# A change to a kernel

A Trainium2 kernel in Tile. Each change is traced through the code before it is run; then its result is given, and at the end why.

## The inputs

The reference program's inputs, by name, type and shape:

~~~text
L0_attn_x: float32 [8, 512, 128]
L0_attn_W_q: float32 [128, 128]
L0_attn_b_q: float32 [128]
L0_attn_W_k: float32 [128, 128]
L0_attn_b_k: float32 [128]
L0_attn_W_v: float32 [128, 128]
L0_attn_b_v: float32 [128]
L0_attn_W_o: float32 [128, 128]
L0_attn_b_o: float32 [128]
L0_attn_rel_k_table: float32 [5, 8]
L0_attn_rel_v_table: float32 [5, 8]
L0_ffn_Wqkv: float32 [6, 128, 3072]
L0_ffn_q_scale: float32 [6, 64]
L0_ffn_k_scale: float32 [6, 64]
L0_ffn_Wo: float32 [6, 1024, 128]
L0_ffn_ln_g: float32 [6, 128]
L0_ffn_ln_b: float32 [6, 128]
L0_ffn_W1: float32 [6, 128, 682]
L0_ffn_b1: float32 [6, 682]
L0_ffn_W2: float32 [6, 341, 128]
L0_ffn_b2: float32 [6, 128]
~~~

## The kernel

This version passes the check below. Parts that the changes do not touch are left out, as marked.

~~~python
import math
from contextlib import ExitStack
import numpy as np
import concourse.bass as bass
import concourse.tile as tile
from concourse import mybir
from concourse._compat import with_exitstack
from concourse.masks import make_identity
F32 = mybir.dt.float32
F32R = mybir.dt.float32r
BF16 = mybir.dt.bfloat16
I32 = mybir.dt.int32
AF = mybir.ActivationFunctionType
ALU = mybir.AluOpType
AX = mybir.AxisListType
PSUM = bass.MemoryType.PSUM
P = 128
B, S, E = 8, 512, 128
NT = S // P
NEG = -1.0e30
AH, AD = 16, 8
INV = 1.0 / math.sqrt(AD)
DEPTH = 6
H, D = 16, 64
INNER = H * D
W = 32
AHEAD_B = 600
AHEAD_F = 0
NW = P // W
QK_SCALE = 8.0
DFF = int(E * 4 * 2 / 3)
FCH = [(c, min(P, DFF - c)) for c in range(0, DFF, P)]
LN_EPS = 1e-5
RSQRT = float(0x5F3759DF)
def rsqrt(nc, y, x, t):
    nc.vector.tensor_scalar(y.bitcast(I32), x.bitcast(I32), -0.5, RSQRT, ALU.mult, ALU.add)
    for _ in range(3):
        nc.vector.tensor_mul(t, x, y)
        nc.vector.scalar_tensor_tensor(t, t, -0.5, y, ALU.mult, ALU.mult)
        nc.vector.scalar_tensor_tensor(y, t, 1.5, y, ALU.add, ALU.mult)
@with_exitstack
def kernel_body(ctx: ExitStack, tc: tile.TileContext, i: dict, out: bass.AP):
    nc = tc.nc
    const = ctx.enter_context(tc.tile_pool(name="const", bufs=1))
    state = ctx.enter_context(tc.tile_pool(name="state", bufs=1))
    ident = const.tile([P, P], F32, name="ident")
    make_identity(nc, ident)
    ident_b = const.tile([P, P], BF16, name="ident_b")
    nc.vector.tensor_copy(ident_b, ident)
    xt = state.tile([P, B, S + 1], F32, name="xt")
    nc.vector.memset(xt[:, :, 0:1], 0.0)
    rel_attention(tc, i, ident, ident_b, xt, out)
    local_layers(tc, i, ident, ident_b, xt, out)
@with_exitstack
def rel_attention(ctx: ExitStack, tc, i, ident, ident_b, xt, out):
    nc = tc.nc
    cp = ctx.enter_context(tc.tile_pool(name="a_const", bufs=1))
    p2 = ctx.enter_context(tc.tile_pool(name="a_p2", bufs=2))
    p4 = ctx.enter_context(tc.tile_pool(name="a_p4", bufs=4))
    p8 = ctx.enter_context(tc.tile_pool(name="a_p8", bufs=8))
    ps_s = ctx.enter_context(tc.tile_pool(name="a_s", bufs=2, space=PSUM))
    ps_t = ctx.enter_context(tc.tile_pool(name="a_t", bufs=3, space=PSUM))
    ps_o = ctx.enter_context(tc.tile_pool(name="a_o", bufs=1, space=PSUM))
    masks = []
    for n in ("a_mask", "a_maskT"):
        f = p2.tile([P, P + 1], F32, name="a_mask_f")
        nc.sync.dma_start(out=f, in_=i[n])
        m = cp.tile([P, P + 1], BF16, name=n)
        nc.vector.tensor_copy(m, f)
        masks.append(m)
    mask, maskT = masks
    first = cp.tile([P, 1], F32, name="a_first")
    nc.sync.dma_start(out=first, in_=i["a_first"])
    wqkv = cp.tile([P, 3, E], F32, name="a_wqkv")
    for n, w in enumerate(("W_q", "W_k", "W_v")):
        nc.sync.dma_start(out=wqkv[:, n, :], in_=i[w])
    wo = cp.tile([P, E], F32, name="a_wo")
    nc.sync.dma_start(out=wo, in_=i["W_o"])
    bias = {}
    for name, src, rel in (
        ("q", "b_q", None),
        ("k0", "b_k", ("rel_k", 0)),
        ("k1", "b_k", ("rel_k", 1)),
        ("k2", "b_k", ("rel_k", 2)),
        ("v0", "b_v", ("rel_v", 0)),
        ("v1", "b_v", ("rel_v", 1)),
        ("v2", "b_v", ("rel_v", 2)),
        ("o", "b_o", None),
    ):
        t = cp.tile([P, E], F32, name=f"a_bias_{name}")
        nc.sync.dma_start(out=t, in_=i[src].partition_broadcast(P))
        if rel is not None:
            r = cp.tile([P, AD], F32, name=f"a_rel_{name}")
            nc.sync.dma_start(out=r, in_=i[rel[0]][rel[1]].partition_broadcast(P))
            t3 = t.rearrange("p (h d) -> p h d", d=AD)
            nc.vector.tensor_add(t3, t3, r.unsqueeze(1).to_broadcast([P, AH, AD]))
        bias[name] = t
    vpads = []
    for n in range(2):
        v = cp.tile([P, NT, AH, 32], F32, name=f"a_v{n}")
        nc.gpsimd.memset(v, 0.0)
        nc.gpsimd.memset(v[:, :, :, AD : AD + 1], 1.0)
        vpads.append(v)
    qs, ks = [], []
    for n in range(2 * NT):
        t = cp.tile([P, AH, 32], F32, name=f"a_qs{n}")
        nc.gpsimd.memset(t, 0.0)
        qs.append(t)
    for n in range(2):
        t = cp.tile([P, AH, 32], F32, name=f"a_ks{n}")
        nc.gpsimd.memset(t, 0.0)
        nc.gpsimd.memset(t[:, :, 3 * AD : 3 * AD + 2], 1.0)
        ks.append(t)
    def heads(t):
        return t.rearrange("p (h d) -> p h d", d=AD)
    def wide(t):
        return t.unsqueeze(2).to_broadcast([P, AH, AD])
    def twice(t):
        return heads(t).unsqueeze(2).to_broadcast([P, AH, 2, AD])
    def turn(src, dst, t):
        tr = ps_t.tile([P, 4, P], F32, name="a_turn_ps", tag="t")
        for g in range(4):
            nc.tensor.transpose(
                tr[:, g, :], src[:, 4 * g : 4 * g + 4, :].rearrange("p h r -> p (h r)"), ident
            )
        nc.scalar.copy(dst[:, :, t * P : (t + 1) * P], tr)
    def prepare(b):
        st = {"own": [], "v": [], "b": b}
        x = st["x"] = p2.tile([P, NT, E], F32, name="a_x")
        nc.sync.dma_start(out=x, in_=i["x"][b].rearrange("(t p) e -> p t e", p=P))
        bn = p2.tile([P, NT, 6], F32, name="a_bn")
        mv = p2.tile([P, NT, 2], F32, name="a_mv")
# ... lines 133 to 135 left out
        var = p2.tile([P, NT], F32, name="a_var")
        nc.vector.tensor_scalar_add(var, mv[:, :, 1], LN_EPS)
        rstd = p2.tile([P, NT], F32, name="a_rstd")
        rsqrt(nc, rstd, var, p2.tile([P, NT], F32, name="a_rt"))
        tr = ps_t.tile([P, S], F32, name="a_xn_ps", tag="t")
        for t in range(NT):
            xn = p2.tile([P, E], F32, name="a_xn")
            nc.vector.tensor_scalar(
                xn, x[:, t, :], mv[:, t, 0:1], rstd[:, t : t + 1], ALU.subtract, ALU.mult
            )
            nc.tensor.transpose(tr[:, t * P : (t + 1) * P], xn, ident)
        nc.scalar.copy(xt[:, b, 1 : S + 1], tr)
        nc.gpsimd.tensor_add(x, x, bias["o"].unsqueeze(1).to_broadcast([P, NT, E]))
        st["qT"] = p2.tile([P, 4, S], F32R, name="a_qT")
        st["kT"] = p2.tile([P, 4, S], F32R, name="a_kT")
        vs = vpads[b % 2]
        for t in range(NT):
            ps = ps_t.tile([P, 3, E], F32, name="a_tok_ps", tag="t")
            nc.tensor.matmul(
                ps.rearrange("p a e -> p (a e)"),
                lhsT=xt[:, b, 1 + t * P : 1 + (t + 1) * P],
                rhs=wqkv.rearrange("p a e -> p (a e)"),
                start=True,
                stop=True,
            )
            q = p2.tile([P, E], F32, name="a_q")
            k0 = p2.tile([P, E], F32, name="a_k0")
            k2 = p2.tile([P, E], F32, name="a_k2")
            v2 = p8.tile([P, E], F32, name="a_v2")
            nc.vector.tensor_add(q, ps[:, 0, :], bias["q"])
            nc.vector.tensor_add(k0, ps[:, 1, :], bias["k0"])
            nc.vector.tensor_add(k2, ps[:, 1, :], bias["k2"])
            nc.vector.tensor_add(v2, ps[:, 2, :], bias["v2"])
            nc.vector.tensor_add(vs[:, t, :, 0:AD], heads(ps[:, 2, :]), heads(bias["v0"]))
            ps1 = ps_t.tile([P, 2, E], F32, name="a_tok1_ps", tag="t")
            nc.tensor.matmul(
                ps1.rearrange("p a e -> p (a e)"),
                lhsT=xt[:, b, t * P : (t + 1) * P],
                rhs=wqkv[:, 1:3, :].rearrange("p a e -> p (a e)"),
                start=True,
                stop=True,
            )
            k1 = p2.tile([P, E], F32, name="a_k1")
            v1 = p8.tile([P, E], F32, name="a_v1")
            nc.vector.tensor_add(k1, ps1[:, 0, :], bias["k1"])
            nc.vector.tensor_add(v1, ps1[:, 1, :], bias["v1"])
            st["v"].append((v1, v2))
            qr, kr = qs[(b % 2) * NT + t], ks[t % 2]
            hi = qr[:, :, 0 : 2 * AD].rearrange("p h (a d) -> p h a d", a=2)
            nc.scalar.copy(hi.bitcast(F32R), twice(q))
            nc.vector.tensor_sub(
                qr[:, :, 2 * AD : 3 * AD].bitcast(F32R), heads(q), qr[:, :, 0:AD]
            )
            hi = kr[:, :, 0 : 4 * AD].rearrange("p h (a d) -> p h a d", a=4)[:, :, 0:3:2, :]
            nc.scalar.copy(hi.bitcast(F32R), twice(k0))
            nc.vector.tensor_sub(kr[:, :, AD : 2 * AD].bitcast(F32R), heads(k0), kr[:, :, 0:AD])
            turn(qr, st["qT"], t)
            turn(kr, st["kT"], t)
            s = p8.tile([P, 2, AH], F32, name="a_s")
            nc.gpsimd.tensor_mul(k1, k1, q)
            nc.gpsimd.tensor_mul(k2, k2, q)
            nc.vector.tensor_reduce(s[:, 0, :], heads(k1), AX.X, ALU.add)
            nc.vector.tensor_reduce(s[:, 1, :], heads(k2), AX.X, ALU.add)
            if t == 0:
                nc.vector.tensor_scalar_add(s[:, 0, :], s[:, 0, :], first)
            st["own"].append(s)
        return st
    def maxima(st):
        b = st["b"]
        st["qmT"] = p2.tile([P, 4, S], F32R, name="a_qmT")
        for t in range(NT):
            n_keys = (t + 1) * P
            k0 = max(t * P - 1, 0)
            mx = p2.tile([P, AH], F32, name="a_mx")
            for g in range(4):
                for j in range(0, 4, 2):
                    sc = ps_s.tile([P, 2, S], F32, name="a_sc_ps")
                    for a in range(2):
                        r = 32 * (j + a)
                        nc.tensor.matmul(
                            sc[:, a, :n_keys],
                            lhsT=st["qT"][r : r + 3 * AD, g, t * P : (t + 1) * P],
                            rhs=st["kT"][r : r + 3 * AD, g, :n_keys],
                            start=True,
                            stop=False,
                            skip_group_check=True,
                        )
                        nc.tensor.matmul(
                            sc[:, a, k0:n_keys],
                            lhsT=ident_b,
                            rhs=mask[:, P + 1 - (n_keys - k0) :],
                            start=False,
                            stop=True,
                            skip_group_check=True,
                        )
                    h = 4 * g + j
                    nc.vector.reduce_max(mx[:, h : h + 2], sc[:, :, :n_keys], axis=AX.X)
            s, qr = st["own"][t], qs[(b % 2) * NT + t]
            nc.vector.tensor_max(mx, mx, s[:, 0, :])
            nc.vector.tensor_max(mx, mx, s[:, 1, :])
            nm = p2.tile([P, AH], F32, name="a_nm")
            nc.vector.tensor_scalar_mul(nm, mx, -1.0)
            hi = qr[:, :, 3 * AD]
            nc.vector.tensor_copy(hi.bitcast(F32R), nm)
            nc.vector.tensor_sub(qr[:, :, 3 * AD + 1].bitcast(F32R), nm, hi)
            turn(qr, st["qmT"], t)
            nc.vector.tensor_add(s, s, nm.unsqueeze(1).to_broadcast([P, 2, AH]))
            nc.scalar.activation(s, s, AF.Exp, scale=INV)
    def values(st):
        vs = vpads[st["b"] % 2]
        st["o"] = p2.tile([P, 4, S], F32, name="a_ou")
        later = []
        for g in range(4):
            o = ps_o.tile([P, S], F32, name="a_o_ps")
            for c in range(NT):
                n = S - c * P
                prs = []
                for j in range(4):
                    r = slice(32 * j, 32 * j + 3 * AD + 2)
                    ps = ps_t.tile([P, S], F32, name="a_st_ps", tag="t")
                    nc.tensor.matmul(
                        ps[:, :n],
                        lhsT=st["kT"][r, g, c * P : (c + 1) * P],
                        rhs=st["qmT"][r, g, c * P :],
                        start=True,
                        stop=False,
                        skip_group_check=True,
                    )
                    m = min(n, P + 1)
                    nc.tensor.matmul(
                        ps[:, :m],
                        lhsT=ident_b,
                        rhs=maskT[:, :m],
                        start=False,
                        stop=True,
                        skip_group_check=True,
                    )
                    pr = p8.tile([P, S], F32, name="a_p")
                    nc.scalar.activation(pr[:, :n], ps[:, :n], AF.Exp, scale=INV)
                    prs.append(pr)
                later.append((g, c, n, prs, o))
                if len(later) > 1:
                    product(st, vs, *later.pop(0))
        for step in later:
            product(st, vs, *step)
    def product(st, vs, g, c, n, prs, o):
        for j, pr in enumerate(prs):
            nc.tensor.matmul(
                o[32 * j : 32 * j + 32, c * P :],
                lhsT=vs[:, c, 4 * g + j, :],
                rhs=pr[:, :n],
                start=(c == 0),
                stop=(c == NT - 1),
                skip_group_check=True,
            )
        if c == NT - 1:
            nc.vector.tensor_copy(st["o"][:, g, :], o)
    def join(st, t):
        s, (v1, v2) = st["own"][t], st["v"][t]
        tr = ps_t.tile([P, 4, P], F32, name="a_ou_ps", tag="t")
        for g in range(4):
            nc.tensor.transpose(tr[:, g, :], st["o"][:, g, t * P : (t + 1) * P], ident)
        got = tr.rearrange("p g (h d) -> p (g h) d", d=32)
        rs = p2.tile([P, AH], F32, name="a_rs")
        nc.vector.tensor_add(rs, s[:, 0, :], s[:, 1, :])
        nc.vector.tensor_add(rs, rs, got[:, :, AD])
        nc.vector.reciprocal(rs, rs)
        nc.gpsimd.tensor_mul(heads(v1), heads(v1), wide(s[:, 0, :]))
        nc.gpsimd.tensor_mul(heads(v2), heads(v2), wide(s[:, 1, :]))
        nc.gpsimd.tensor_add(v1, v1, v2)
        o = p2.tile([P, E], F32, name="a_o")
        nc.vector.tensor_add(heads(o), got[:, :, 0:AD], heads(v1))
        nc.vector.tensor_mul(heads(o), heads(o), wide(rs))
        tr = ps_t.tile([P, P], F32, name="a_oT_ps", tag="t")
        nc.tensor.transpose(tr, o, ident)
        oT = p2.tile([P, P], F32, name="a_oT")
        nc.scalar.copy(oT, tr)
        y = ps_t.tile([P, E], F32, name="a_y_ps", tag="t")
        nc.tensor.matmul(y, lhsT=oT, rhs=wo, start=True, stop=True)
        at = st["x"][:, t, :]
        nc.vector.tensor_add(at, at, y)
        if t == NT - 1:
            nc.sync.dma_start(
                out=out[st["b"]].rearrange("(t p) e -> p t e", p=P), in_=st["x"]
            )
    st = prepare(0)
    for b in range(B):
        maxima(st)
        after = prepare(b + 1) if b + 1 < B else None
        values(st)
        for t in range(NT):
            join(st, t)
        st = after
@with_exitstack
def local_layers(ctx: ExitStack, tc, i, ident, ident_b, xt, out):
    nc = tc.nc
    cp = ctx.enter_context(tc.tile_pool(name="b_const", bufs=1))
    wp = ctx.enter_context(tc.tile_pool(name="b_w", bufs=2))
    w1p = ctx.enter_context(tc.tile_pool(name="b_w1", bufs=1))
    p1 = ctx.enter_context(tc.tile_pool(name="b_p1", bufs=1))
    p2 = ctx.enter_context(tc.tile_pool(name="b_p2", bufs=2))
    p3 = ctx.enter_context(tc.tile_pool(name="b_p3", bufs=3))
    vp = ctx.enter_context(tc.tile_pool(name="b_vw", bufs=10))
    ps_qk = ctx.enter_context(tc.tile_pool(name="b_qk", bufs=2, space=PSUM))
    ps_sc = ctx.enter_context(tc.tile_pool(name="b_sc", bufs=2, space=PSUM))
    ps_x = ctx.enter_context(tc.tile_pool(name="b_x", bufs=4, space=PSUM))
    mask_f = p1.tile([P, 2, NW, 2 * W], F32, name="mask_f", tag="fsq")
    nc.sync.dma_start(out=mask_f, in_=i["b_mask"])
    masks = cp.tile([P, 2, NW, 2 * W], BF16, name="masks")
    nc.vector.tensor_copy(masks, mask_f)
    ones = cp.tile([P, P], F32, name="ones")
    nc.vector.memset(ones, 1.0)
    mean_w = cp.tile([P, P], F32, name="mean_w")
    nc.vector.memset(mean_w, 1.0 / E)
    last = {}
    def in_turn(step):
        ins = step.ins
        if "any" in last:
            tc.add_manual_dep(
                ins,
                last["any"].name,
                mybir.DependencyInfo(mybir.DependencyClass.NoSync, mybir.DependencyReason.DATA),
                reason="one table at a time",
            )
        last["any"] = ins
    def split(hi, lo, x, lo_engine=None):
        nc.scalar.copy(hi, x)
        (lo_engine or nc.vector).tensor_sub(lo, x, hi.bitcast(F32))
    def product(ps, lhs, rhs):
        (ah, al), (bh, bl) = lhs, rhs
        nc.tensor.matmul(ps, lhsT=ah, rhs=bh, start=True, stop=False)
        nc.tensor.matmul(ps, lhsT=ah, rhs=bl, start=False, stop=False)
        nc.tensor.matmul(ps, lhsT=al, rhs=bh, start=False, stop=True)
    def load(l):
        w = {}
        raw = wp.tile([P, 2 * DFF], F32, name="w1", bufs=1)
        nc.sync.dma_start(out=raw, in_=i["W1"][l])
        w["1"] = [wp.tile([P, 2 * DFF], F32R, name=f"w1_{k}", bufs=1) for k in ("hi", "lo")]
        split(*w["1"], raw)
        w["2"] = wp.tile([P, len(FCH), E], F32, name="w2", bufs=1)
        for n, (c, m) in enumerate(FCH):
            nc.sync.dma_start(out=w["2"][:m, n, :], in_=i["W2"][l, c : c + m, :])
        w["g"] = wp.tile([P, 3], F32, name="wg")
        for n, k in enumerate(("ln_g", "ln_b", "b2")):
            nc.sync.dma_start(out=w["g"][:, n : n + 1], in_=i[k][l].unsqueeze(1))
        w["b1"] = wp.tile([P, 2, len(FCH)], F32, name="wb1")
# ... lines 382 to 388 left out
    def load_tables(l):
        sc = wp.tile([P, 4, D], F32, name="wsc", bufs=1)
# ... lines 391 to 394 left out
        rot = wp.tile([P, 4, NT, D], F32, name="wrot")
# ... lines 396 to 401 left out
    def load_projection(l, n):
        halves = []
        for c in (2 * n, 2 * n + 1):
            raw = wp.tile([P, 512], F32, name="wqk_raw")
            nc.sync.dma_start(out=raw, in_=i["Wqk"][l, c])
            hi = w1p.tile([P, 512], F32R, name=f"wqk_hi{c}")
            lo = w1p.tile([P, 512], F32R, name=f"wqk_lo{c}")
            split(hi, lo, raw)
            halves.append((hi, lo))
        return halves
    def load_values(l):
        wv = p1.tile([P, INNER], F32, name="wv_raw")
        nc.sync.dma_start(out=wv, in_=i["Wv"][l])
        wo = p1.tile([P, H // 2, E], F32, name="wo_raw")
        nc.sync.dma_start(out=wo, in_=i["Wo"][l].rearrange("(c p) e -> p c e", p=P))
        wvT = p3.tile([P, H // 2, P], F32, name="wvT", tag="wide")
        for c in range(2):
            tr = ps_x.tile([P, 4, P], F32, name="wvT_ps", tag="x")
# ... lines 420 to 424 left out
        hi = w1p.tile([P, 4, 4, E], F32R, name="wvo_hi")
        lo = w1p.tile([P, 4, 4, E], F32R, name="wvo_lo")
# ... lines 427 to 429 left out
        for p in range(2):
            r = slice(D * p, D * p + D)
            for g in range(2):
                ps = ps_x.tile([P, 4, P], F32, name="wvo_ps", tag="x")
# ... lines 434 to 442 left out
                if (p, g) != (0, 0):
                    yield
    def shift_copy(dst, b, engine):
        engine(dst[0 : E // 2, :], xt[0 : E // 2, b, 1 : S + 1])
        engine(dst[E // 2 : E, :], xt[E // 2 : E, b, 0:S])
    def shifted(b):
        hi = p2.tile([P, S], F32R, name="xs_hi")
        lo = p2.tile([P, S], F32R, name="xs_lo")
        shift_copy(hi, b, nc.scalar.copy)
        for r, c in ((slice(0, E // 2), slice(1, S + 1)), (slice(E // 2, E), slice(0, S))):
            nc.vector.tensor_sub(lo[r, :], xt[r, b, c], hi[r, :].bitcast(F32))
        return hi, lo
    def halves(xs, t):
        return [x[:, t * P : (t + 1) * P] for x in xs]
    def project(n, part):
        l, b, t = tiles[n]
        if part == 0:
            ready[n] = {"ss": p2.tile([P, 2, H], F32, name="ss")}
        xs, w, ss = streams[l, b], projections[l, part], ready[n]["ss"]
        cos, sin = (
            tables[l][:, 2 * part + m, t, :].rearrange("p (a d) -> p a d", a=2) for m in range(2)
        )
        def wide(x):
            return x.unsqueeze(1).to_broadcast([P, H, D // 2])
        q = p2.tile([P, H, 2, D // 2], F32, name="q", bufs=4)
        v = p3.tile([P, H, 2, D // 2], F32, name="rot", tag="wide")
        sq = p2.tile([P, 2, H, D // 2], F32, name="sq")
        for a in range(2):
            ps = ps_qk.tile([P, H, D // 2], F32, name="qk_ps")
            product(ps.rearrange("p h d -> p (h d)"), halves(xs, t), w[a])
            nc.vector.tensor_mul(q[:, :, a], ps, wide(cos[:, a, :]))
            nc.vector.tensor_mul(v[:, :, 1 - a], ps, wide(sin[:, 1 - a, :]))
            with tc.high_priority(offset=AHEAD_B):
                nc.scalar.activation(sq[:, a], ps, AF.Square)
        nc.gpsimd.tensor_add(q, q, v)
        nc.vector.tensor_reduce(
            ss[:, part, :], sq.rearrange("p a h d -> p h a d"), AX.XY, ALU.add
        )
        ready[n][part] = q.rearrange("p h a d -> p h (a d)")
        if part == 0:
            return
        nc.vector.tensor_scalar_max(ss, ss, 1e-24)
        r = p2.tile([P, 2, H], F32, name="rn")
        rsqrt(nc, r, ss, p2.tile([P, 2, H], F32, name="rn_t"))
        for m in range(2):
            q = ready[n][m]
            nc.gpsimd.tensor_mul(q, q, r[:, m, :].unsqueeze(2).to_broadcast([P, H, D]))
    def key_tile():
        return p2.tile([P, H // 2, W + P], F32, name="kT", bufs=3)
    def turn_q(n):
        turned[n] = {"q": p2.tile([P, H // 2, P], F32, name="qT")}
        turn(ready[n][0], [(turned[n]["q"], slice(0, P))])
    def turn_k(n):
        t = tiles[n][2]
        kT = keyed.pop(n, None)
        if kT is None:
            kT = key_tile()
            nc.vector.memset(kT[:, :, 0:W], 0.0)
        to = [(kT[:, :, W : W + P], slice(0, P))]
        if t + 1 < NT:
            keyed[n + 1] = key_tile()
            to.append((keyed[n + 1][:, :, 0:W], slice(P - W, P)))
        turn(ready.pop(n)[1], to)
        turned[n]["k"] = kT
    def turn(q, dst):
        for c in range(2):
            tr = ps_x.tile([P, 4, P], F32, name="qkT_ps", tag="x")
            for m in range(4):
                hp = 4 * c + m
                nc.tensor.transpose(
                    tr[:, m, :], q[:, 2 * hp : 2 * hp + 2, :].rearrange("p h d -> p (h d)"), ident
                )
            with tc.high_priority(offset=AHEAD_B):
                for to, of in dst:
                    nc.scalar.copy(to[:, 4 * c : 4 * c + 4, :], tr[:, :, of])
    def scores(n, p):
        t = tiles[n][2]
        if p == 0:
            probs[n] = {
                "pr": p2.tile([P, 2, 2, NW, 2 * W], F32, name="pr"),
                "mx": p2.tile([P, 2, 2, NW], F32, name="mx"),
                "sm": p2.tile([P, 2 * 2 * NW], F32, name="sm"),
            }
        pr, mx, sm = (probs[n][k] for k in ("pr", "mx", "sm"))
        qT, kT = turned[n]["q"], turned[n]["k"]
        mask = masks[:, 0 if t == 0 else 1].rearrange("p w k -> p (w k)")
        ps = ps_sc.tile([P, 2, NW, 2 * W], F32, name="sc_ps")
# ... lines 530 to 568 left out
        pT = p2.tile([P, 2, 2, NW, 2, W], F32, name="pT")
# ... lines 570 to 573 left out
    def values(n, js):
        l, b, t = tiles[n]
        if js[0] == 0:
            valued[n] = [vp.tile([P, 2, 2, E], F32, name="vw") for _ in range(NW)]
        for j in js:
            ps = ps_x.tile([P, 512], F32, name="v_ps", tag="x")
            product(ps, halves(streams[l, b], t), joint[l][j])
            v = p3.tile([P, 512], F32, name="v")
            with tc.high_priority(offset=AHEAD_B):
                nc.scalar.copy(v, ps)
            for w in range(NW):
                nc.sync.dma_start(
                    out=valued[n][w][32 * j : 32 * j + 32].rearrange("p a g e -> p (a g e)"),
                    in_=v[W * w : W * w + W, :],
                )
    def attend(n):
        t, pT = tiles[n][2], probs.pop(n)
        y = ps_x.tile([P, E], F32, name="y_ps", tag="x")
# ... lines 592 to 605 left out
        ys = p2.tile([P, E], F32, name="ys")
# ... lines 607 to 609 left out
    def add(n):
        l, b, t = tiles[n]
        yT = ps_x.tile([P, P], F32, name="yT_ps", tag="x")
        nc.tensor.transpose(yT, attended.pop(n), ident)
        at = xt[:, b, 1 + t * P : 1 + (t + 1) * P]
        nc.vector.tensor_add(at, at, yT)
    def feed_forward(l, b, w):
        yield
        xs = p1.tile([P, S], F32, name="fx")
        shift_copy(xs, b, nc.vector.tensor_copy)
        mean = ps_x.tile([P, S], F32, name="mean_ps", tag="x")
# ... lines 621 to 624 left out
        sq = p1.tile([P, S], F32, name="fsq")
        nc.scalar.activation(sq, xs, AF.Square)
        var = ps_x.tile([P, NT], F32, name="var_ps", tag="x")
# ... lines 628 to 635 left out
        ve = p1.tile([P, NT], F32, name="ve")
        nc.vector.tensor_scalar_add(ve, var, LN_EPS)
        rstd = p1.tile([P, NT], F32, name="rstd")
        rsqrt(nc, rstd, ve, p1.tile([P, NT], F32, name="rstd_t"))
# ... lines 640 to 642 left out
        dg = p1.tile([P, NT, P], F32, name="dg", tag="fsq")
# ... lines 644 to 648 left out
        wide = ps_x.tile([P, S], F32, name="rstd_ps", tag="x")
# ... lines 650 to 656 left out
        hi = p1.tile([P, S], F32R, name="fx_hi")
        lo = p1.tile([P, S], F32R, name="fx_lo")
# ... lines 659 to 662 left out
        for n, (c, m) in enumerate(FCH):
            gate = ps_x.tile([P, S], F32, name="gate_ps", tag="x")
# ... lines 665 to 667 left out
        for n, (c, m) in enumerate(FCH):
            h = p3.tile([P, S], F32, name="h")
# ... lines 670 to 676 left out
        for n, (c, m) in enumerate(FCH):
            h = hidden[n]
            val = ps_x.tile([P, S], F32, name="val_ps", tag="x")
# ... lines 680 to 686 left out
        y = ps_x.tile([P, S], F32, name="f_ps", tag="x")
# ... lines 688 to 695 left out
        at = xt[:, b, 1 : S + 1]
# ... lines 697 to 699 left out
    def finish(b):
        res = p1.tile([P, NT, E], F32, name="res", tag="fsq")
        rows = out[b].rearrange("(t p) e -> p t e", p=P)
        nc.sync.dma_start(out=res, in_=rows)
        tr = ps_x.tile([P, NT, P], F32, name="fin_ps", tag="x")
        for t in range(NT):
            nc.tensor.transpose(tr[:, t, :], xt[:, b, 1 + t * P : 1 + (t + 1) * P], ident)
        nc.vector.tensor_add(res, res, tr)
        nc.sync.dma_start(out=rows, in_=res)
# ... lines 709 to 712 left out
    def have(n):
        return 0 <= n < len(tiles)
    with tc.manual_schedule(engines={nc.tensor.engine}):
# ... lines 716 to 718 left out
        for n in range(-2, len(tiles) + 2):
# ... lines 720 to 731 left out
            def step_on():
                with tc.high_priority(offset=AHEAD_F):
                    for x in steps + making:
                        next(x, None)
            def projection(part):
                if have(n + 2):
                    project(n + 2, part)
                    if new_layer is not None:
                        projections[new_layer, part] = load_projection(new_layer, part)
            def if_any(m, step, *args):
                if have(m):
                    step(m, *args)
# ... lines 744 to 774 left out
    scale = base[None, :] ** ((pos - S // 2) / (W // 2)).astype(np.float64)[:, None]
# ... lines 776 to 793 left out
def kernel(**inputs):
# ... lines 795 to 799 left out
    qT = np.arange(P + 1)[None, :]
# ... lines 801 to 814 left out
    wqkv = given["L0_ffn_Wqkv"]
# ... lines 816 to 821 left out
    feeds, args = {}, {}
    for n, a in arrays.items():
        feeds[f"in_{n}"] = a
        args[n] = nc.dram_tensor(
            f"in_{n}", a.shape, mybir.dt.from_np(a.dtype), kind="ExternalInput"
        ).ap()
    out = nc.dram_tensor("out_0", (B, S, E), F32, kind="ExternalOutput").ap()
# ... lines 829 to 833 left out
~~~

## The check

Each version is built for the chip and then run in the instruction-level simulator with its race detector on. The run must end, and the outputs must be finite and agree with the reference within bounds. A version can fail by a data race, a semaphore race, a deadlock, NaN or inf, wrong values, a read of memory that it has not written, or a refusal by the build. The simulator fills memory that was never written with NaN and refuses most reads of bytes that still belong to an earlier tile. Tile gives a tile its slot at its first write; tiles of one tag take their slots in the order in which the code first writes them, while other ready work may be reordered; a deadlock over slots is found when the kernel is built. The race detector takes semaphore waits and drains, with what follows from them, as order. Queue order serves between TensorE's matmuls and transposes, except in the row-tile case below; on another engine it does not order a compute instruction's write after an earlier compute instruction's read, whatever the distance. It also counts as data races, when nothing orders them, two engines on one PSUM bank and 32-partition quadrant, reads included; two matmuls from different row tiles of one tiling mode into one bank and quadrant; and two Pool instructions in which different Q7 cores both read or both write the same 16 partitions, the cores being counted from each operand's start partition. A wait on an engine's compute instruction covers its earlier compute instructions. Most reads of SBUF or PSUM bytes last written under another tensor's name are refused, padding included.

## Change 1, to the kernel above

~~~diff
--- before.py
+++ after.py
@@ -56,26 +56,29 @@
     nc = tc.nc
     cp = ctx.enter_context(tc.tile_pool(name="a_const", bufs=1))
     p2 = ctx.enter_context(tc.tile_pool(name="a_p2", bufs=2))
+    p3 = ctx.enter_context(tc.tile_pool(name="a_p3", bufs=3))
     p4 = ctx.enter_context(tc.tile_pool(name="a_p4", bufs=4))
-    p8 = ctx.enter_context(tc.tile_pool(name="a_p8", bufs=8))
-    ps_s = ctx.enter_context(tc.tile_pool(name="a_s", bufs=2, space=PSUM))
-    ps_t = ctx.enter_context(tc.tile_pool(name="a_t", bufs=3, space=PSUM))
+    p6 = ctx.enter_context(tc.tile_pool(name="a_p6", bufs=6))
+    p9 = ctx.enter_context(tc.tile_pool(name="a_p9", bufs=9))
+    ps_s = ctx.enter_context(tc.tile_pool(name="a_s", bufs=3, space=PSUM))
+    ps_e = ctx.enter_context(tc.tile_pool(name="a_e", bufs=2, space=PSUM))
+    ps_t = ctx.enter_context(tc.tile_pool(name="a_t", bufs=2, space=PSUM))
     ps_o = ctx.enter_context(tc.tile_pool(name="a_o", bufs=1, space=PSUM))
-    masks = []
-    for n in ("a_mask", "a_maskT"):
-        f = p2.tile([P, P + 1], F32, name="a_mask_f")
-        nc.sync.dma_start(out=f, in_=i[n])
-        m = cp.tile([P, P + 1], BF16, name=n)
-        nc.vector.tensor_copy(m, f)
-        masks.append(m)
-    mask, maskT = masks
-    first = cp.tile([P, 1], F32, name="a_first")
-    nc.sync.dma_start(out=first, in_=i["a_first"])
+    work = {}
+    def rows(x, b):
+        return x[b].rearrange("(t p) e -> p t e", p=P)
+    def fetch(b):
+        x = p2.tile([P, NT, E], F32, name="a_x", bufs=1)
+        nc.sync.dma_start(out=x, in_=rows(i["x"], b))
+        work[b] = {"x": x, "own": [], "v": [], "kv": [], "q": [], "mx": {}, "p": {}}
+    def fetch_again(b):
+        x = work[b]["x"] = p2.tile([P, NT, E], F32, name="a_res", bufs=1)
+        nc.sync.dma_start(out=x, in_=rows(i["x"], b))
+        nc.gpsimd.tensor_add(x, x, bias["o"].unsqueeze(1).to_broadcast([P, NT, E]))
+    fetch(0)
     wqkv = cp.tile([P, 3, E], F32, name="a_wqkv")
     for n, w in enumerate(("W_q", "W_k", "W_v")):
-        nc.sync.dma_start(out=wqkv[:, n, :], in_=i[w])
-    wo = cp.tile([P, E], F32, name="a_wo")
-    nc.sync.dma_start(out=wo, in_=i["W_o"])
+        nc.scalar.dma_start(out=wqkv[:, n, :], in_=i[w])
     bias = {}
     for name, src, rel in (
         ("q", "b_q", None),
@@ -91,18 +94,24 @@
         nc.sync.dma_start(out=t, in_=i[src].partition_broadcast(P))
         if rel is not None:
             r = cp.tile([P, AD], F32, name=f"a_rel_{name}")
-            nc.sync.dma_start(out=r, in_=i[rel[0]][rel[1]].partition_broadcast(P))
+            nc.scalar.dma_start(out=r, in_=i[rel[0]][rel[1]].partition_broadcast(P))
             t3 = t.rearrange("p (h d) -> p h d", d=AD)
-            nc.vector.tensor_add(t3, t3, r.unsqueeze(1).to_broadcast([P, AH, AD]))
+            nc.gpsimd.tensor_add(t3, t3, r.unsqueeze(1).to_broadcast([P, AH, AD]))
         bias[name] = t
-    vpads = []
-    for n in range(2):
-        v = cp.tile([P, NT, AH, 32], F32, name=f"a_v{n}")
-        nc.gpsimd.memset(v, 0.0)
-        nc.gpsimd.memset(v[:, :, :, AD : AD + 1], 1.0)
-        vpads.append(v)
+    masks = []
+    for n in ("a_mask", "a_maskT"):
+        f = p2.tile([P, P + 1], F32, name="a_mask_f", bufs=1)
+        nc.sync.dma_start(out=f, in_=i[n])
+        m = cp.tile([P, P + 1], BF16, name=n)
+        nc.gpsimd.tensor_copy(m, f)
+        masks.append(m)
+    mask, maskT = masks
+    first = cp.tile([P, 1], F32, name="a_first")
+    nc.sync.dma_start(out=first, in_=i["a_first"])
+    wo = cp.tile([P, E], F32, name="a_wo")
+    nc.sync.dma_start(out=wo, in_=i["W_o"])
     qs, ks = [], []
-    for n in range(2 * NT):
+    for n in range(4):
         t = cp.tile([P, AH, 32], F32, name=f"a_qs{n}")
         nc.gpsimd.memset(t, 0.0)
         qs.append(t)
@@ -111,23 +120,41 @@
         nc.gpsimd.memset(t, 0.0)
         nc.gpsimd.memset(t[:, :, 3 * AD : 3 * AD + 2], 1.0)
         ks.append(t)
+    qt, qz = [], []
+    for n in range(2):
+        t = cp.tile([P, 4, 4, P], F32R, name=f"a_qt{n}")
+        nc.vector.memset(t.bitcast(F32), 0.0)
+        qt.append(t)
+    for n in range(2):
+        t = cp.tile([P, 4, 4, S], F32R, name=f"a_qz{n}")
+        for j in range(4):
+            nc.gpsimd.memset(t[:, j].bitcast(F32), 0.0)
+        qz.append(t)
+    vpads = []
+    for n in range(2):
+        v = cp.tile([P, NT, AH, 32], F32, name=f"a_v{n}")
+        nc.gpsimd.memset(v, 0.0)
+        nc.gpsimd.memset(v[:, :, :, AD : AD + 1], 1.0)
+        vpads.append(v)
     def heads(t):
         return t.rearrange("p (h d) -> p h d", d=AD)
     def wide(t):
         return t.unsqueeze(2).to_broadcast([P, AH, AD])
     def twice(t):
         return heads(t).unsqueeze(2).to_broadcast([P, AH, 2, AD])
-    def turn(src, dst, t):
+    def turn(src):
         tr = ps_t.tile([P, 4, P], F32, name="a_turn_ps", tag="t")
         for g in range(4):
             nc.tensor.transpose(
                 tr[:, g, :], src[:, 4 * g : 4 * g + 4, :].rearrange("p h r -> p (h r)"), ident
             )
-        nc.scalar.copy(dst[:, :, t * P : (t + 1) * P], tr)
-    def prepare(b):
-        st = {"own": [], "v": [], "b": b}
-        x = st["x"] = p2.tile([P, NT, E], F32, name="a_x")
-        nc.sync.dma_start(out=x, in_=i["x"][b].rearrange("(t p) e -> p t e", p=P))
+        return tr
+    def spread(dst, cols, tr):
+        for j in range(4):
+            r = slice(32 * j, 32 * j + 32)
+            nc.scalar.copy(dst[r, j, :, cols], tr[r])
+    def norm(b):
+        x = work[b]["x"]
         bn = p2.tile([P, NT, 6], F32, name="a_bn")
         mv = p2.tile([P, NT, 2], F32, name="a_mv")
         for t in range(NT):
@@ -145,156 +172,172 @@
             )
             nc.tensor.transpose(tr[:, t * P : (t + 1) * P], xn, ident)
         nc.scalar.copy(xt[:, b, 1 : S + 1], tr)
-        nc.gpsimd.tensor_add(x, x, bias["o"].unsqueeze(1).to_broadcast([P, NT, E]))
-        st["qT"] = p2.tile([P, 4, S], F32R, name="a_qT")
-        st["kT"] = p2.tile([P, 4, S], F32R, name="a_kT")
-        vs = vpads[b % 2]
-        for t in range(NT):
-            ps = ps_t.tile([P, 3, E], F32, name="a_tok_ps", tag="t")
+    def project(b, t):
+        w = work[b]
+        ps = ps_t.tile([P, 3, E], F32, name="a_tok_ps", tag="t")
+        nc.tensor.matmul(
+            ps.rearrange("p a e -> p (a e)"),
+            lhsT=xt[:, b, 1 + t * P : 1 + (t + 1) * P],
+            rhs=wqkv.rearrange("p a e -> p (a e)"),
+            start=True,
+            stop=True,
+        )
+        kv = p4.tile([P, 2, E], F32, name="a_kv")
+        nc.scalar.copy(kv, ps[:, 1:3, :])
+        q = p2.tile([P, E], F32, name="a_q")
+        nc.vector.tensor_add(q, ps[:, 0, :], bias["q"])
+        kv1 = p4.tile([P, 2, E], F32, name="a_kv1")
+        if t == 0:
+            nc.gpsimd.memset(kv1[0:1], 0.0)
+        else:
+            nc.sync.dma_start(out=kv1[0:1], in_=w["kv"][t - 1][0][P - 1 : P])
+        nc.sync.dma_start(out=kv1[1:P], in_=kv[0 : P - 1])
+        w["kv"].append((kv, kv1))
+        k0 = p2.tile([P, E], F32, name="a_k0")
+        nc.gpsimd.tensor_add(k0, kv[:, 0, :], bias["k0"])
+        qr, kr = qs[t], ks[t % 2]
+        nc.gpsimd.memset(qr[:, :, 3 * AD : 3 * AD + 2], 0.0)
+        hi = qr[:, :, 0 : 2 * AD].rearrange("p h (a d) -> p h a d", a=2)
+        nc.scalar.copy(hi.bitcast(F32R), twice(q))
+        nc.vector.tensor_sub(qr[:, :, 2 * AD : 3 * AD].bitcast(F32R), heads(q), qr[:, :, 0:AD])
+        hi = kr[:, :, 0 : 4 * AD].rearrange("p h (a d) -> p h a d", a=4)[:, :, 0:3:2, :]
+        nc.scalar.copy(hi.bitcast(F32R), twice(k0))
+        nc.vector.tensor_sub(kr[:, :, AD : 2 * AD].bitcast(F32R), heads(k0), kr[:, :, 0:AD])
+        w["q"].append(q)
+    def own(b, t):
+        w = work[b]
+        q, (kv, kv1) = w["q"][t], w["kv"][t]
+        k1 = p2.tile([P, E], F32, name="a_k1")
+        k2 = p2.tile([P, E], F32, name="a_k2")
+        nc.gpsimd.tensor_add(k1, kv1[:, 0, :], bias["k1"])
+        nc.gpsimd.tensor_add(k2, kv[:, 0, :], bias["k2"])
+        s = p9.tile([P, 2, AH], F32, name="a_s")
+        nc.gpsimd.tensor_mul(k1, k1, q)
+        nc.gpsimd.tensor_mul(k2, k2, q)
+        nc.vector.tensor_reduce(s[:, 0, :], heads(k1), AX.X, ALU.add)
+        nc.vector.tensor_reduce(s[:, 1, :], heads(k2), AX.X, ALU.add)
+        if t == 0:
+            nc.vector.tensor_scalar_add(s[:, 0, :], s[:, 0, :], first)
+        w["own"].append(s)
+    def turn_q(b, t):
+        spread(qt[t % 2], slice(0, P), turn(qs[t]))
+    def turn_k(b, t):
+        w = work[b]
+        if t == 0:
+            w["kT"] = p3.tile([P, 4, S], F32R, name="a_kT")
+        nc.scalar.copy(w["kT"][:, :, t * P : (t + 1) * P], turn(ks[t % 2]))
+    def maxima(b, t, g):
+        w = work[b]
+        if g == 0:
+            w["mx"][t] = p2.tile([P, AH], F32, name="a_mx")
+        n = (t + 1) * P
+        m = {1: 4, 2: 2, 3: 1, 4: 1}[t + 1]
+        first_key = max(t * P - 1, 0)
+        width = n - first_key
+        for j in range(0, 4, m):
+            sc = ps_s.tile([P, S], F32, name="a_sc_ps")
+            sc = sc[:, : m * n].rearrange("p (a k) -> p a k", a=m)
             nc.tensor.matmul(
-                ps.rearrange("p a e -> p (a e)"),
-                lhsT=xt[:, b, 1 + t * P : 1 + (t + 1) * P],
-                rhs=wqkv.rearrange("p a e -> p (a e)"),
+                sc[:, :, first_key:],
+                lhsT=ident_b,
+                rhs=mask[:, P + 1 - width :].unsqueeze(1).to_broadcast([P, m, width]),
                 start=True,
-                stop=True,
-            )
-            q = p2.tile([P, E], F32, name="a_q")
-            k0 = p2.tile([P, E], F32, name="a_k0")
-            k2 = p2.tile([P, E], F32, name="a_k2")
-            v2 = p8.tile([P, E], F32, name="a_v2")
-            nc.vector.tensor_add(q, ps[:, 0, :], bias["q"])
-            nc.vector.tensor_add(k0, ps[:, 1, :], bias["k0"])
-            nc.vector.tensor_add(k2, ps[:, 1, :], bias["k2"])
-            nc.vector.tensor_add(v2, ps[:, 2, :], bias["v2"])
-            nc.vector.tensor_add(vs[:, t, :, 0:AD], heads(ps[:, 2, :]), heads(bias["v0"]))
-            ps1 = ps_t.tile([P, 2, E], F32, name="a_tok1_ps", tag="t")
+                stop=False,
+                skip_group_check=True,
+            )
+            for a in range(m):
+                nc.tensor.matmul(
+                    sc[:, a, :],
+                    lhsT=qt[t % 2][:, j + a, g, :],
+                    rhs=w["kT"][:, g, :n],
+                    start=False,
+                    stop=a == m - 1,
+                    skip_group_check=True,
+                )
+            h = 4 * g + j
+            nc.vector.reduce_max(w["mx"][t][:, h : h + m], sc, axis=AX.X)
+            yield
+    def take_off(b, t):
+        w = work[b]
+        s, mx, qr = w["own"][t], w["mx"].pop(t), qs[t]
+        nc.vector.tensor_max(mx, mx, s[:, 0, :])
+        nc.vector.tensor_max(mx, mx, s[:, 1, :])
+        nm = p2.tile([P, AH], F32, name="a_nm")
+        nc.vector.tensor_scalar_mul(nm, mx, -1.0)
+        hi = qr[:, :, 3 * AD]
+        nc.vector.tensor_copy(hi.bitcast(F32R), nm)
+        nc.vector.tensor_sub(qr[:, :, 3 * AD + 1].bitcast(F32R), nm, hi)
+        nc.vector.tensor_add(s, s, nm.unsqueeze(1).to_broadcast([P, 2, AH]))
+        nc.scalar.activation(s, s, AF.Exp, scale=INV)
+    def turn_again(b, t):
+        spread(qz[b % 2], slice(t * P, (t + 1) * P), turn(qs[t]))
+    def value(b, t):
+        w = work[b]
+        kv, kv1 = w["kv"][t]
+        nc.gpsimd.tensor_add(
+            vpads[b % 2][:, t, :, 0:AD], heads(kv[:, 1, :]), heads(bias["v0"])
+        )
+        v1 = p9.tile([P, E], F32, name="a_v1")
+        v2 = p9.tile([P, E], F32, name="a_v2")
+        nc.gpsimd.tensor_add(v1, kv1[:, 1, :], bias["v1"])
+        nc.gpsimd.tensor_add(v2, kv[:, 1, :], bias["v2"])
+        w["v"].append((v1, v2))
+    def exponentials(b, g, c):
+        w = work[b]
+        n = S - c * P
+        m = {4: 1, 3: 1, 2: 2, 1: 4}[NT - c]
+        width = min(n, P + 1)
+        prs = []
+        for j in range(0, 4, m):
+            ps = ps_e.tile([P, S], F32, name="a_st_ps")
+            ps = ps[:, : m * n].rearrange("p (a k) -> p a k", a=m)
             nc.tensor.matmul(
-                ps1.rearrange("p a e -> p (a e)"),
-                lhsT=xt[:, b, t * P : (t + 1) * P],
-                rhs=wqkv[:, 1:3, :].rearrange("p a e -> p (a e)"),
+                ps[:, :, :width],
+                lhsT=ident_b,
+                rhs=maskT[:, :width].unsqueeze(1).to_broadcast([P, m, width]),
                 start=True,
-                stop=True,
-            )
-            k1 = p2.tile([P, E], F32, name="a_k1")
-            v1 = p8.tile([P, E], F32, name="a_v1")
-            nc.vector.tensor_add(k1, ps1[:, 0, :], bias["k1"])
-            nc.vector.tensor_add(v1, ps1[:, 1, :], bias["v1"])
-            st["v"].append((v1, v2))
-            qr, kr = qs[(b % 2) * NT + t], ks[t % 2]
-            hi = qr[:, :, 0 : 2 * AD].rearrange("p h (a d) -> p h a d", a=2)
-            nc.scalar.copy(hi.bitcast(F32R), twice(q))
-            nc.vector.tensor_sub(
-                qr[:, :, 2 * AD : 3 * AD].bitcast(F32R), heads(q), qr[:, :, 0:AD]
-            )
-            hi = kr[:, :, 0 : 4 * AD].rearrange("p h (a d) -> p h a d", a=4)[:, :, 0:3:2, :]
-            nc.scalar.copy(hi.bitcast(F32R), twice(k0))
-            nc.vector.tensor_sub(kr[:, :, AD : 2 * AD].bitcast(F32R), heads(k0), kr[:, :, 0:AD])
-            turn(qr, st["qT"], t)
-            turn(kr, st["kT"], t)
-            s = p8.tile([P, 2, AH], F32, name="a_s")
-            nc.gpsimd.tensor_mul(k1, k1, q)
-            nc.gpsimd.tensor_mul(k2, k2, q)
-            nc.vector.tensor_reduce(s[:, 0, :], heads(k1), AX.X, ALU.add)
-            nc.vector.tensor_reduce(s[:, 1, :], heads(k2), AX.X, ALU.add)
-            if t == 0:
-                nc.vector.tensor_scalar_add(s[:, 0, :], s[:, 0, :], first)
-            st["own"].append(s)
-        return st
-    def maxima(st):
-        b = st["b"]
-        st["qmT"] = p2.tile([P, 4, S], F32R, name="a_qmT")
-        for t in range(NT):
-            n_keys = (t + 1) * P
-            k0 = max(t * P - 1, 0)
-            mx = p2.tile([P, AH], F32, name="a_mx")
-            for g in range(4):
-                for j in range(0, 4, 2):
-                    sc = ps_s.tile([P, 2, S], F32, name="a_sc_ps")
-                    for a in range(2):
-                        r = 32 * (j + a)
-                        nc.tensor.matmul(
-                            sc[:, a, :n_keys],
-                            lhsT=st["qT"][r : r + 3 * AD, g, t * P : (t + 1) * P],
-                            rhs=st["kT"][r : r + 3 * AD, g, :n_keys],
-                            start=True,
-                            stop=False,
-                            skip_group_check=True,
-                        )
-                        nc.tensor.matmul(
-                            sc[:, a, k0:n_keys],
-                            lhsT=ident_b,
-                            rhs=mask[:, P + 1 - (n_keys - k0) :],
-                            start=False,
-                            stop=True,
-                            skip_group_check=True,
-                        )
-                    h = 4 * g + j
-                    nc.vector.reduce_max(mx[:, h : h + 2], sc[:, :, :n_keys], axis=AX.X)
-            s, qr = st["own"][t], qs[(b % 2) * NT + t]
-            nc.vector.tensor_max(mx, mx, s[:, 0, :])
-            nc.vector.tensor_max(mx, mx, s[:, 1, :])
-            nm = p2.tile([P, AH], F32, name="a_nm")
-            nc.vector.tensor_scalar_mul(nm, mx, -1.0)
-            hi = qr[:, :, 3 * AD]
-            nc.vector.tensor_copy(hi.bitcast(F32R), nm)
-            nc.vector.tensor_sub(qr[:, :, 3 * AD + 1].bitcast(F32R), nm, hi)
-            turn(qr, st["qmT"], t)
-            nc.vector.tensor_add(s, s, nm.unsqueeze(1).to_broadcast([P, 2, AH]))
-            nc.scalar.activation(s, s, AF.Exp, scale=INV)
-    def values(st):
-        vs = vpads[st["b"] % 2]
-        st["o"] = p2.tile([P, 4, S], F32, name="a_ou")
-        later = []
-        for g in range(4):
-            o = ps_o.tile([P, S], F32, name="a_o_ps")
-            for c in range(NT):
-                n = S - c * P
-                prs = []
-                for j in range(4):
-                    r = slice(32 * j, 32 * j + 3 * AD + 2)
-                    ps = ps_t.tile([P, S], F32, name="a_st_ps", tag="t")
-                    nc.tensor.matmul(
-                        ps[:, :n],
-                        lhsT=st["kT"][r, g, c * P : (c + 1) * P],
-                        rhs=st["qmT"][r, g, c * P :],
-                        start=True,
-                        stop=False,
-                        skip_group_check=True,
-                    )
-                    m = min(n, P + 1)
-                    nc.tensor.matmul(
-                        ps[:, :m],
-                        lhsT=ident_b,
-                        rhs=maskT[:, :m],
-                        start=False,
-                        stop=True,
-                        skip_group_check=True,
-                    )
-                    pr = p8.tile([P, S], F32, name="a_p")
-                    nc.scalar.activation(pr[:, :n], ps[:, :n], AF.Exp, scale=INV)
-                    prs.append(pr)
-                later.append((g, c, n, prs, o))
-                if len(later) > 1:
-                    product(st, vs, *later.pop(0))
-        for step in later:
-            product(st, vs, *step)
-    def product(st, vs, g, c, n, prs, o):
-        for j, pr in enumerate(prs):
+                stop=False,
+                skip_group_check=True,
+            )
+            for a in range(m):
+                nc.tensor.matmul(
+                    ps[:, a, :],
+                    lhsT=w["kT"][:, g, c * P : (c + 1) * P],
+                    rhs=qz[b % 2][:, j + a, g, c * P :],
+                    start=False,
+                    stop=a == m - 1,
+                    skip_group_check=True,
+                )
+            pr = p6.tile([P, S], F32, name="a_p")
+            pr = pr[:, : m * n].rearrange("p (a k) -> p a k", a=m)
+            nc.scalar.activation(pr, ps, AF.Exp, scale=INV)
+            prs += [pr[:, a, :] for a in range(m)]
+            yield
+        w["p"][g, c] = prs
+    def product(b, g, c):
+        w = work[b]
+        if (g, c) == (0, 0):
+            w["sum"] = p2.tile([P, 4, S], F32, name="a_ou", bufs=1)
+        if c == 0:
+            w["o"] = ps_o.tile([P, S], F32, name="a_o_ps")
+        o = w["o"]
+        for j, pr in enumerate(w["p"].pop((g, c))):
             nc.tensor.matmul(
                 o[32 * j : 32 * j + 32, c * P :],
-                lhsT=vs[:, c, 4 * g + j, :],
-                rhs=pr[:, :n],
+                lhsT=vpads[b % 2][:, c, 4 * g + j, :],
+                rhs=pr,
                 start=(c == 0),
                 stop=(c == NT - 1),
                 skip_group_check=True,
             )
         if c == NT - 1:
-            nc.vector.tensor_copy(st["o"][:, g, :], o)
-    def join(st, t):
-        s, (v1, v2) = st["own"][t], st["v"][t]
+            nc.vector.tensor_copy(w["sum"][:, g, :], o)
+    def join(b, t):
+        w = work[b]
+        s, (v1, v2) = w["own"][t], w["v"][t]
         tr = ps_t.tile([P, 4, P], F32, name="a_ou_ps", tag="t")
         for g in range(4):
-            nc.tensor.transpose(tr[:, g, :], st["o"][:, g, t * P : (t + 1) * P], ident)
+            nc.tensor.transpose(tr[:, g, :], w["sum"][:, g, t * P : (t + 1) * P], ident)
         got = tr.rearrange("p g (h d) -> p (g h) d", d=32)
         rs = p2.tile([P, AH], F32, name="a_rs")
         nc.vector.tensor_add(rs, s[:, 0, :], s[:, 1, :])
@@ -303,29 +346,67 @@
         nc.gpsimd.tensor_mul(heads(v1), heads(v1), wide(s[:, 0, :]))
         nc.gpsimd.tensor_mul(heads(v2), heads(v2), wide(s[:, 1, :]))
         nc.gpsimd.tensor_add(v1, v1, v2)
-        o = p2.tile([P, E], F32, name="a_o")
-        nc.vector.tensor_add(heads(o), got[:, :, 0:AD], heads(v1))
-        nc.vector.tensor_mul(heads(o), heads(o), wide(rs))
-        tr = ps_t.tile([P, P], F32, name="a_oT_ps", tag="t")
-        nc.tensor.transpose(tr, o, ident)
-        oT = p2.tile([P, P], F32, name="a_oT")
-        nc.scalar.copy(oT, tr)
-        y = ps_t.tile([P, E], F32, name="a_y_ps", tag="t")
-        nc.tensor.matmul(y, lhsT=oT, rhs=wo, start=True, stop=True)
-        at = st["x"][:, t, :]
-        nc.vector.tensor_add(at, at, y)
-        if t == NT - 1:
-            nc.sync.dma_start(
-                out=out[st["b"]].rearrange("(t p) e -> p t e", p=P), in_=st["x"]
-            )
-    st = prepare(0)
+        nc.vector.tensor_add(heads(v2), got[:, :, 0:AD], heads(v1))
+        nc.gpsimd.tensor_mul(heads(v2), heads(v2), wide(rs))
+    def turn_joined(b):
+        w = work[b]
+        tr = ps_t.tile([P, NT, P], F32, name="a_oT_ps", tag="t")
+        for t in range(NT):
+            nc.tensor.transpose(tr[:, t, :], w["v"][t][1], ident)
+        w["oT"] = p2.tile([P, NT, P], F32, name="a_oT", bufs=1)
+        nc.scalar.copy(w["oT"], tr)
+    def give(b):
+        w = work.pop(b)
+        y = ps_t.tile([P, NT, E], F32, name="a_y_ps", tag="t")
+        for t in range(NT):
+            nc.tensor.matmul(y[:, t, :], lhsT=w["oT"][:, t, :], rhs=wo, start=True, stop=True)
+        x = w["x"]
+        nc.vector.tensor_add(x, x, y)
+        nc.sync.dma_start(out=rows(out, b), in_=x)
+    slots = {}
+    def at(u, step, *args):
+        slots.setdefault(u, []).append((step, args))
     for b in range(B):
-        maxima(st)
-        after = prepare(b + 1) if b + 1 < B else None
-        values(st)
+        u = 16 * b
+        if b:
+            at(u - 38, fetch, b)
+        at(u - 32, norm, b)
         for t in range(NT):
-            join(st, t)
-        st = after
+            v = u + 4 * t
+            at(v - 29, project, b, t)
+            at(v - 27, own, b, t)
+            at(v - 24, turn_q, b, t)
+            at(v - 23, turn_k, b, t)
+            at(v - 16, take_off, b, t)
+            at(v - 14, turn_again, b, t)
+            at(v - 13, value, b, t)
+            at(u + 17 + t, join, b, t)
+        at(u + 18, fetch_again, b)
+        at(u + 23, turn_joined, b)
+        at(u + 25, give, b)
+    def run(step, args):
+        step(*args)
+    with tc.manual_schedule(engines={nc.tensor.engine}):
+        for u in range(-40, 16 * B + 26):
+            b, s = divmod(u, 16)
+            exps = exponentials(b, s // 4, s % 4) if 0 <= b < B else iter(())
+            b, k = divmod(u + 20, 16)
+            maxs = maxima(b, k // 4, k % 4) if 0 <= b < B else iter(())
+            other = slots.get(u, [])
+            b, s = divmod(u - 1, 16)
+            if 0 <= b < B:
+                other = [(product, (b, s // 4, s % 4))] + other
+            for n in range(4):
+                next(exps, None)
+                next(maxs, None)
+                if n == 0:
+                    for x in other[:1]:
+                        run(*x)
+                if n == 2:
+                    for x in other[1:]:
+                        run(*x)
+            next(exps, None)
+            next(maxs, None)
 @with_exitstack
 def local_layers(ctx: ExitStack, tc, i, ident, ident_b, xt, out):
     nc = tc.nc
~~~

### Trace

1. Hunks in order.
 - Pools: new a_p3 (3), a_p6 (6), a_p9 (9); PSUM a_s 3, a_e 2, a_t 2, a_o 1.
 - `fetch`/`fetch_again`: a_x and a_res, one buffer each. Some loads move to the scalar queue, and some adds and casts to Pool.
 - `qs` shrinks to 4; new zeroed `qt` (2) and `qz` (2); `vpads` set up later.
 - `turn` returns its PSUM tile; `spread` writes block-diagonal copies.
 - `norm`, `project`, `own`, `turn_q`, `turn_k`, `maxima`, `take_off`, `turn_again`, `value`, `exponentials`, `product`, `join`, `turn_joined` and `give` replace prepare, values and the old join; the row shift becomes an SBUF DMA.
 - A slot table over u from -40 to 153 fixes TensorE order with `manual_schedule`.

2. PSUM: 3+2+2+1 = 8 banks, and each tile is at most 512 fp32. This fills PSUM exactly.

3. SBUF in bytes per partition, padded to 32.
 - Outer: 512+256+16416 = 17184.
 - cp: 1536+4096+192+576+32+512+8192+4096+16384+65536+16384 = 117536.
 - p2: x and res 4096, mask_f 544, bn 192, mv 64, three small 192, xn/q/k0/k1/k2 5120, mx/nm/rs 384, ou 8192, oT 2048 = 20832.
 - p3 24576; p4 8192; p6 12288; p9 1152+9216 = 10368.
 - The total is 210976. The Trainium skill's SBUF page gives about 208 KiB usable on trn2. That leaves about 1,800 bytes: it fits, narrowly.

4. Maxima arithmetic. For t=0, n=128, m=4, width=128. For t=1, n=256, m=2, first_key=127, width=129. For t=3, n=512, m=1, width=129. The mask matmul has `start=True` on part of the bank; the score matmuls use `start=False` over all n columns. Could columns outside the mask keep old sums? The PSUM page says `first_mm` clears the bits of the whole bank in the written quadrants, and a later matmul overwrites where the bit is clear. All m*n columns are therefore fresh before `reduce_max`. All operands start at partition 0 with K=128, so no two row tiles meet in one bank.

5. Zero blocks. `spread` writes `dst[r, j, :, cols]` for rows 32j to 32j+31 only; the other rows hold the memset zero. `kT` holds all four heads, finite, so only head j contributes. Rows 24 and 25 of `kT` are ones. Do they disturb the maxima now that full rows are contracted? `nc.gpsimd.memset(qr[:, :, 3 * AD : 3 * AD + 2], 0.0)` clears the matching query rows before `turn_q`. In `turn_again` they hold the split `nm`, as intended.

6. Is the F32R zero fill legal? `nc.vector.memset(t.bitcast(F32), 0.0)` writes F32 zeros that a matmul reads as F32R. The bit pattern is zero under either type. The Trainium skill does not say that the producer's dtype must match, so some doubt stays about a builder check.

7. Shift. kv1 row p is kv row p-1; row 0 comes from row 127 of the previous tile, or from a memset at t=0. Formerly xt's zero column gave the same zero. All 128 rows are written: `kv1[0:1]` and `kv1[1:P]`. Matching values.

8. Generators. For m=1, `exponentials` yields four times and sets `w["p"][g, c]` on the fifth `next`; the driver gives four plus one. `product` for that entry runs one unit later, so the key exists. For c=3, m=4 gives one yield and four slices in `prs`.

9. Fixed buffers, with v = 16b+4t.
 - qs[t]: written v-29, last read by `turn_again` v-14, rewritten v-13.
 - ks: turned at v-23, rewritten v-21.
 - qt: maxima end v-17, the t+2 rewrite is at v-16.
 - qz: read 16b to 16b+15, rewritten from 16b+18.
 - vpads: last product 16b+16, rewritten 16b+19.
 - kT: allocated 16b-23, last used 16b+15, fourth allocation 16b+25.

 None is rewritten early, and Tile orders the engines involved.

10. kv and kv1 have four slots. The fifth `project` comes at v-13, the same unit as `value(b,t)`. Which runs first? `at` appends batch b's steps before batch b+1's, so `value` comes first. v2 has nine slots: its ninth successor, `value(b+2,1)`, is at 16b+23 with `turn_joined(b)`, which is again listed first.

11. a_s has nine slots. s(b,0) is released by `join(b,0)` at 16b+17, but the ninth successor, `own(b+2,1)`, is at 16b+9. Does this deadlock? The blocked instruction is a VectorE reduce, and VectorE is not manually scheduled. It holds one of two k1 and k2 slots. `own(b+2,2)` takes the other pair; `own(b+2,3)` at 16b+17 waits for the first. q for index 4b+13 is needed at 16b+23 and waits on index 4b+11's multiplies, hence on `join(b,0)`. The first TensorE user of the late s is `turn_again(b+2,1)` at 16b+22. Every TensorE instruction that needs it follows the transposes of unit 16b+17, so no cycle forms.

12. a_ou has one slot. Batch b+1's first copy into it comes from product(b+1,0,3) at unit 16b+20, n==0; `join(b,3)`, the old tile's last reader, is later in that unit at n==2. The copy waits and holds the a_o bank. TensorE between the two runs only exponentials and maxima matmuls, which need neither. The next a_o write is in unit 16b+21. The wait resolves.

13. a_p has six slots. Four are live when the next unit makes a fifth, and `product` then runs before the sixth and seventh. a_t tiles are filled and consumed inside one step each, and their evacuations depend only on older work.

14. Engines. Pool instructions touch SBUF only: kv is copied out by ScalarE first, and `heads(v2)` is read from PSUM by VectorE. Pool operands all start at partition 0. ScalarE and VectorE both read the a_tok_ps bank, which Tile serializes within one tensor. `give` puts four single matmuls on disjoint columns; `start` clears bits and leaves data. Each VectorE instruction has at most one PSUM tensor input.

15. a_x: `fetch(b)` at 16b-38, `norm` at 16b-32, the next fetch at 16b-22. a_res: 16b+18 to 16b+25, next at 16b+34. The last step is at 16*7+25 = 137, inside the range. Lines 133 to 135 are left out; they sit in an unchanged loop over x.

16. Weighing. No certain fault was found. The riskiest access is the early claim on s and on a_ou, closed by non-TensorE reordering together with the TensorE order of units 17 to 22. The remaining doubts are the space margin of about 1,800 bytes and the F32 zero fill under F32R. The forecast is a pass.

Verdict before the run: it passes the check (chance of passing: 75 in 100).

### Result

The version passed the check.

## Why change 1 passed

A near version read memory that it had not written, or went out of bounds:

~~~text
RuntimeError: Attempt to read data for sbuf tensor a_mx_364 (id: 76) accessed memory that's partially uninitialized
~~~

From that version to this one (the hunks that bear on the fault; 2 others are left out):

~~~diff
--- before.py
+++ after.py
@@ -71,5 +71,5 @@
         x = p2.tile([P, NT, E], F32, name="a_x", bufs=1)
         nc.sync.dma_start(out=x, in_=rows(i["x"], b))
-        work[b] = {"x": x, "own": [], "v": [], "kv": [], "q": [], "p": {}}
+        work[b] = {"x": x, "own": [], "v": [], "kv": [], "q": [], "mx": {}, "p": {}}
     def fetch_again(b):
         x = work[b]["x"] = p2.tile([P, NT, E], F32, name="a_res", bufs=1)
@@ -220,14 +220,15 @@
             nc.vector.tensor_scalar_add(s[:, 0, :], s[:, 0, :], first)
         w["own"].append(s)
-    def turn_qk(b, t):
+    def turn_q(b, t):
+        spread(qt[t % 2], slice(0, P), turn(qs[t]))
+    def turn_k(b, t):
         w = work[b]
         if t == 0:
             w["kT"] = p3.tile([P, 4, S], F32R, name="a_kT")
-        spread(qt[t % 2], slice(0, P), turn(qs[t]))
         nc.scalar.copy(w["kT"][:, :, t * P : (t + 1) * P], turn(ks[t % 2]))
     def maxima(b, t, g):
         w = work[b]
         if g == 0:
-            w["mx"] = p2.tile([P, AH], F32, name="a_mx")
+            w["mx"][t] = p2.tile([P, AH], F32, name="a_mx")
         n = (t + 1) * P
         m = {1: 4, 2: 2, 3: 1, 4: 1}[t + 1]
@@ -237,4 +238,12 @@
             sc = ps_s.tile([P, S], F32, name="a_sc_ps")
             sc = sc[:, : m * n].rearrange("p (a k) -> p a k", a=m)
+            nc.tensor.matmul(
+                sc[:, :, first_key:],
+                lhsT=ident_b,
+                rhs=mask[:, P + 1 - width :].unsqueeze(1).to_broadcast([P, m, width]),
+                start=True,
+                stop=False,
+                skip_group_check=True,
+            )
             for a in range(m):
                 nc.tensor.matmul(
@@ -242,22 +251,14 @@
                     lhsT=qt[t % 2][:, j + a, g, :],
                     rhs=w["kT"][:, g, :n],
-                    start=True,
-                    stop=False,
+                    start=False,
+                    stop=a == m - 1,
                     skip_group_check=True,
                 )
-            nc.tensor.matmul(
-                sc[:, :, first_key:],
-                lhsT=ident_b,
-                rhs=mask[:, P + 1 - width :].unsqueeze(1).to_broadcast([P, m, width]),
-                start=False,
-                stop=True,
-                skip_group_check=True,
-            )
             h = 4 * g + j
-            nc.vector.reduce_max(w["mx"][:, h : h + m], sc, axis=AX.X)
+            nc.vector.reduce_max(w["mx"][t][:, h : h + m], sc, axis=AX.X)
             yield
     def take_off(b, t):
         w = work[b]
-        s, mx, qr = w["own"][t], w["mx"], qs[t]
+        s, mx, qr = w["own"][t], w["mx"].pop(t), qs[t]
         nc.vector.tensor_max(mx, mx, s[:, 0, :])
         nc.vector.tensor_max(mx, mx, s[:, 1, :])
@@ -369,13 +370,15 @@
         u = 16 * b
         if b:
-            at(u - 35, fetch, b)
-        at(u - 29, norm, b)
+            at(u - 38, fetch, b)
+        at(u - 32, norm, b)
         for t in range(NT):
-            at(u - 27 + 4 * t, project, b, t)
-            at(u - 25 + 4 * t, own, b, t)
-            at(u - 23 + 4 * t, turn_qk, b, t)
-            at(u - 16 + 4 * t, take_off, b, t)
-            at(u - 15 + 4 * t, turn_again, b, t)
-            at(u - 14 + 4 * t, value, b, t)
+            v = u + 4 * t
+            at(v - 29, project, b, t)
+            at(v - 27, own, b, t)
+            at(v - 24, turn_q, b, t)
+            at(v - 23, turn_k, b, t)
+            at(v - 16, take_off, b, t)
+            at(v - 14, turn_again, b, t)
+            at(v - 13, value, b, t)
             at(u + 17 + t, join, b, t)
         at(u + 18, fetch_again, b)
~~~

The easiest place to break is the hand-over of the row maxima. `maxima(b, t + 1, 0)` and `take_off(b, t)` share unit 16b+4t-16 for t = 0 to 2, and the driver calls `next(maxs, None)` before any slot step. So the tile of t+1 exists before `take_off` reads the tile of t. `w["mx"][t] = p2.tile(...)` with `w["mx"].pop(t)` keeps the two apart, and the two a_mx slots hold both.

The near version had one `w["mx"]` in the same unit (`at(u - 16 + 4 * t, take_off, b, t)`). At u = -16, `maxima(0, 1, 0)` had replaced it, and one `reduce_max` with m = 2 had written columns 0:2 of 16. The message names a_mx as partially uninitialized; the read is likely `nc.vector.tensor_max(mx, mx, s[:, 0, :])`. The rule comes from the check: a version can fail by a read of memory that it has not written.

The near version also gave each score matmul `start=True`. By the skill's PSUM page, a later start clears the earlier head's bits, so the mask matmul would overwrite part or all of its scores where m > 1. The single mask-first `start=True` prevents that.

On a chip. No chip run of this version is shown, and a pass in the simulator leaves that open.

The trace in hindsight. The forecast was right, but no step examined the mx tile that the near version broke. Step 16 named s and a_ou as the riskiest accesses and left that hand-over unchecked. Step 4 closed the other change properly: one start per bank, scores added after it.

Step 14 is false in "`heads(v2)` is read from PSUM by VectorE": v2 is an SBUF tile from `p9`, which VectorE writes there; the PSUM input is `got`. Its legality conclusion still holds.

Recounting step 3 gives 210976 bytes and about 1,800 spare, as stated. The unit numbers of steps 9 to 12 also hold. The pass settles, for this check, the F32 zero fill of step 6, the space margin and the slot waits of steps 11 and 12. Step 15 set aside left-out lines.

To carry over. When a software-pipelined loop keeps a tile in a shared dictionary entry, check the call order inside the unit where one stage's last reader meets the next stage's allocation, and key the entry by stage.
